# A change to a kernel

A Trainium2 kernel in raw Bass for eight cores. Each change is traced through the code before it is run; then its result is given, and at the end why.

## The inputs

The reference program's inputs, by name, type and shape, before any split over the cores:

~~~text
x: float32 [2, 1024, 256]
cond_1024: float32 [2, 256]
L0_cond_W: float32 [512, 512]
L0_cond_W_b: float32 [512]
L0_cond_U: float32 [512, 256]
L0_cond_U_b: float32 [256]
L0_attn_Wq: float32 [1024, 128]
L0_attn_Wk: float32 [256, 128]
L0_attn_Wv: float32 [256, 128]
L0_attn_Wo: float32 [256, 1024]
L0_attn_q_phase_angle: float32 [16]
L0_attn_alibi_log_slopes: float32 [16]
L0_cond2_W1: float32 [256, 256]
L0_cond2_b1: float32 [256]
L0_cond2_W2: float32 [256, 256]
L0_cond2_b2: float32 [256]
L0_ffn_Wg: float32 [8, 256]
L0_ffn_bg: float32 [8]
L0_ffn_W1: float32 [8, 64, 256]
L0_ffn_W2: float32 [8, 256, 64]
~~~

## The kernel

This version passes the check below. Parts that the changes do not touch are left out, as marked.

~~~python
from contextlib import ExitStack
import concourse.bass as bass
import numpy as np
from concourse import mybir
F32 = mybir.dt.float32
F16 = mybir.dt.float16
U32 = mybir.dt.uint32
I32 = mybir.dt.int32
ACT = mybir.ActivationFunctionType
ALU = mybir.AluOpType
AX = mybir.AxisListType
P = 128
B, T, D = 2, 1024, 256
CORES = 8
STRIPES = CORES // B
ROWS = T // STRIPES
KT = D // P
G3 = 3 * D
GT = G3 // P
WSCALE = 64.0
STEPS = 16
CHUNKS = T // STEPS
QUAD = 4
WARM = 4
AGREE = 2.0 ** -18
HEADS, GROUPS, HD = 16, 4, 64
REP = HEADS // GROUPS
INNER = HEADS * HD
IC = INNER // P
NB = T // P
KEY_CHUNKS = P // STEPS
QW = P // STRIPES
HALF_T = T // 2
SCORE_SCALE = HD ** -0.5
POS_SCALE = 16.0
PEAK_SCALE = 32.0
MASKED, MASK_STEP = -60000.0, 32.0
RING = 4
LAG = 3
ROUND = 1.5 * 2.0 ** 23
TURN = (6.28125, 0.0019340515136718750, 2 * np.pi - 6.28125 - 0.0019340515136718750)
PI_BELOW = 3.1415925
EXPERTS, RANK = 8, 64
ER = EXPERTS * RANK
MT = ER // P
QB = ROWS // P
FFN_SCALE = 2.0
TOK, POS = 0, 1
class Kept:
    pass
def build(nc, ins, out):
    with ExitStack() as ctx:
        def sb(name, shape, dt=F32):
            return ctx.enter_context(nc.sbuf_tensor(name, shape, dt))
# ... lines 55 to 82 left out
            attention_phase(nc, phase, ctx, out, kept)
def gru_phase(nc, ctx, sems, ins, kept):
    def sb(name, shape, dt=F32):
        return ctx.enter_context(nc.sbuf_tensor(name, shape, dt))
    def sem(name):
        return sems.enter_context(nc.semaphore(name))
    w_hi, w_lo = sb("w_hi", [P, 2 * KT, G3], F16), sb("w_lo", [P, 2 * KT, G3], F16)
    bias = sb("bias", [P, GT])
    scaled_bias = sb("scaled_bias", [P, GT])
    h0T = sb("h0T", [P, KT])
    xp_hi, xp_lo = sb("xp_hi", [P, GT, STEPS, CHUNKS], F16), sb("xp_lo", [P, GT, STEPS, CHUNKS], F16)
    wide = [P, KT, CHUNKS]
    starts = [sb(f"start{i}", wide) for i in range(4)]
    h32 = [sb(f"h32_{i}", wide) for i in range(2)]
    rh32, rh_hi, rh_lo = sb("rh32", wide), sb("rh_hi", wide, F16), sb("rh_lo", wide, F16)
    uh32, uh_hi, uh_lo = sb("uh32", wide), sb("uh_hi", wide, F16), sb("uh_lo", wide, F16)
    t32, t_hi, t_lo = sb("t32", wide), sb("t_hi", wide, F16), sb("t_lo", wide, F16)
    r_gate = sb("r_gate", wide)
    u_gate, u_not = [sb(f"u_gate{i}", wide) for i in range(2)], [sb(f"u_not{i}", wide) for i in range(2)]
    decay, miss, move = sb("decay", wide), sb("miss", wide), sb("move", wide)
    miss_sq = sb("miss_sq", [P, KT, CHUNKS - 1])
    worst = sb("worst", [P, 1])
    apart = sb("apart", [P, 1])
    ones = sb("ones", [P, 1])
    unsettled = sb("unsettled", [1, 1], I32)
    table_out = sb("table_out", [P, 1])
    angle, whole_turns = sb("angle", [P, HEADS]), sb("whole_turns", [P, HEADS])
    sin, half_sin, cos = sb("sin", [P, HEADS]), sb("half_sin", [P, HEADS]), sb("cos", [P, HEADS])
    slope, slope_rest = sb("slope", [P, HEADS]), sb("slope_rest", [P, HEADS])
    slope_part = sb("slope_part", [P, 3, HEADS], F16)
    wq_raw = sb("wq_raw", [P, HEADS, HD // 2, 2])
    wq_turned = sb("wq_turned", [P, HEADS, HD // 2, 2])
    even, odd = sb("even", [P, HEADS // 2, HD // 2]), sb("odd", [P, HEADS // 2, HD // 2])
    key_rows, ident_in_time, mask_q_in_time = sb("key_rows", [P, T], F16), sb("ident_in_time", [P, P], F16), sb("mask_q_in_time", [P, P], F16)
    wkv_raw = sb("wkv_raw", [P, 2, GROUPS * HD])
    c_bias = sb("c_bias", [P, 2, KT])
    c_sum, c_sig, c_h = sb("c_sum", [P, KT]), sb("c_sig", [P, KT]), sb("c_h", [P, KT])
# ... lines 120 to 123 left out
    banks = [ctx.enter_context(nc.psum_tensor(f"gru_bank{i}", [P, 512], F32)) for i in range(8)]
    r_bank, u_bank, c_bank, cand_bank, side_bank = banks[0:2], banks[2:4], banks[4:6], banks[6], banks[7]
    cand = cand_bank[:, 0:KT * CHUNKS].rearrange("p (k j) -> p k j", k=KT)
    x_in = [sem(f"x_in{c}") for c in range(2)]
# ... lines 128 to 137 left out
    start_set = sem("start_set")
    t_hi_set, t_lo_set, uh_hi_set, uh_lo_set = sem("t_hi_set"), sem("t_lo_set"), sem("uh_hi_set"), sem("uh_lo_set")
    rh_hi_set, rh_lo_set = sem("rh_hi_set"), sem("rh_lo_set")
    r_sum, u_sum, c_sum_set = sem("r_sum"), sem("u_sum"), sem("c_sum_set")
    r_set, u_set, c_set = sem("r_set"), sem("u_set"), sem("c_set")
    rh32_set, uh32_set, t32_set, h32_set = sem("rh32_set"), sem("uh32_set"), sem("t32_set"), sem("h32_set")
    decay_set = sem("decay_set")
    hist_hi_set, hist_lo_set = sem("hist_hi_set"), sem("hist_lo_set")
    moved, compared, counted = sem("moved"), sem("compared"), sem("counted")
    verdict = {name: sem(f"verdict_{name}") for name in ("pe", "act", "dve", "pool")}
    W_PARTS = (slice(0, 2 * D), slice(2 * D, G3))
    units = [(c, m) for c in range(2) for m in range(GT)]
    HALF_STEPS, HALF_CHUNKS = STEPS // 2, CHUNKS // 2
    R, U, C = 0, 1, 2
    LAYER_AT = 3
# ... lines 153 to 156 left out
    TURNED = 2
# ... lines 158 to 161 left out
    def in_blocks(state):
        return state.rearrange("p k (b j) -> p k b j", j=KEY_CHUNKS)
    def by_head(a, n):
        return a.rearrange("p (h a) -> p h a", a=1).broadcast_to((a.shape[0], a.shape[1], n))
    def sums(bank, l):
        return bank[(l // QUAD) % 2][:, :].rearrange("p (m q j) -> p m q j", m=KT, q=QUAD)[:, :, l % QUAD, :]
    def until_settled(engine, name, one_pass):
# ... lines 169 to 181 left out
    TABLES, REST, COND, LATE, KEYS = 16 * 2, 16 * 7, 16 * 2, 16 * 5, 16 * 3
# ... lines 183 to 220 left out
    def _(pool):
        G = nc.gpsimd
        done = 0
        def step(op):
            nonlocal done
            op.then_inc(prepared, 1)
            done += 1
            pool.wait_ge(prepared, done)
# ... lines 229 to 235 left out
        pool.wait_ge(bias_in, 16)
        G.tensor_scalar(scaled_bias[:, :], bias[:, :], WSCALE, None, ALU.mult).then_inc(bias_set, 1)
        step(G.memset(ones[:, :], 1.0))
        def x_high(c):
            pool.wait_ge(x_in[c], 16)
            at = slice(HALF_CHUNKS * c, HALF_CHUNKS * (c + 1))
            for k in range(KT):
                G.tensor_copy(xT_hi[:, k, :, at], xT[:, k, HALF_T * c:HALF_T * (c + 1)].rearrange("p (j l) -> p l j", l=STEPS)).then_inc(x_hi_set[c], 1)
# ... lines 244 to 248 left out
        def by_key(to, of):
            blocks = of.shape[1] // P
            step(G.tensor_copy(to.rearrange("p (b l j) -> p b l j", b=blocks, l=STEPS), of.rearrange("p (b j l) -> p b l j", b=blocks, l=STEPS)))
        def keys():
            pool.wait_ge(keys_in, KEYS)
            by_key(kept.ident_by_key[:, :], ident_in_time[:, :])
            by_key(kept.mask_q[:, :], mask_q_in_time[:, :])
            for g in range(GROUPS):
                by_key(kept.k_a[64:P, g, :], key_rows[64:P, :])
        def rotation():
            pool.wait_ge(wq_in, 16)
            for n in range(2):
                half = slice(HEADS // 2 * n, HEADS // 2 * (n + 1))
                raw, cos_w, sin_w = wq_raw[:, half, :, :], by_head(cos[:, half], HD // 2), by_head(sin[:, half], HD // 2)
                for x, first, second, op in ((0, cos_w, sin_w, ALU.subtract), (1, sin_w, cos_w, ALU.add)):
                    step(G.tensor_tensor(even[:, :, :], raw[:, :, :, 0], first, ALU.mult))
                    step(G.tensor_tensor(odd[:, :, :], raw[:, :, :, 1], second, ALU.mult))
                    step(G.tensor_tensor(wq_turned[:, half, :, x], even[:, :, :], odd[:, :, :], op))
                pool.sem_inc(rotated, 1)
# ... lines 268 to 297 left out
        def history():
            for q in range(STEPS):
                pool.wait_ge(hist_hi_set, q + 1)
                G.tensor_tensor(kept.hist_lo[:, :, :, q, :], in_blocks(h32[q % 2][:, :, :]), kept.hist_hi[:, :, :, q, :], ALU.subtract).then_inc(hist_lo_set, 1)
            pool.sem_inc(hist_hi_set, -STEPS)
# ... lines 303 to 305 left out
    def _(act):
        A = nc.scalar.activation
# ... lines 308 to 312 left out
        def weights_high(n, part):
            at = W_PARTS[part]
            act.wait_ge(w_in[n][part], 16)
            for k in range(KT * n, KT * (n + 1)):
                A(w_hi[:, k, at], w_raw[:, k, at], ACT.Copy, scale=WSCALE).then_inc(w_hi_set, 1)
        def x_high(c):
            act.wait_ge(x_in[c], 16)
            at = slice(HALF_CHUNKS * c, HALF_CHUNKS * (c + 1))
            for k in range(KT):
                A(xT_hi[:, k, :, at], xT[:, k, HALF_T * c:HALF_T * (c + 1)].rearrange("p (j l) -> p l j", l=STEPS), ACT.Copy).then_inc(x_hi_set[c], 1)
        act.wait_ge(angles_set, 1)
        A(sin[:, :], angle[:, :], ACT.Sin)
        A(half_sin[:, :], angle[:, :], ACT.Sin, scale=0.5).then_inc(sines_set, 1)
        act.wait_ge(slope_in, 16)
        A(slope[64:67, :], slope[64:67, :], ACT.Exp).then_inc(slope_exp_set, 1)
        act.wait_ge(bias_set, 1)
        A(table_out[:, :], scaled_bias[:, 0:1], ACT.Sigmoid)
        weights_high(0, 0)
        x_high(0)
# ... lines 332 to 338 left out
        def preparation():
            for j, (raw, hi, _) in enumerate(early):
                if j == 0:
                    act.wait_ge(tables_in, TABLES)
                if j >= TURNED:
                    act.wait_ge(rotated, j - TURNED + 1)
                A(hi, raw, ACT.Copy, scale=WSCALE)
                yield
                A(raw, raw, ACT.Copy, scale=WSCALE).then_inc(part_hi_set, 1)
                yield
            act.wait_ge(late_in, LATE)
            for raw, hi in late:
                A(hi, raw, ACT.Copy, scale=WSCALE)
                yield
                A(raw, raw, ACT.Copy, scale=WSCALE)
                yield
        def layer(n, to):
            if n == 0:
                act.wait_ge(small_in, 16)
            act.wait_ge(layer_sums, n + 1)
            for m in range(KT):
                if n == 0:
                    A(c_sum[:, m:m + 1], side_bank[:, m:m + 1], ACT.Identity, bias=c_bias[:, n, m:m + 1])
                last = A(to[:, m:m + 1], side_bank[:, m:m + 1], ACT.Sigmoid, bias=c_bias[:, n, m:m + 1])
            last.then_inc(layer_act, 1)
        def keep(q):
            act.wait_ge(h32_set, q + 1)
            A(kept.hist_hi[:, :, :, q, :], in_blocks(h32[q % 2][:, :, :]), ACT.Copy).then_inc(hist_hi_set, 1)
        def from_zero(l):
            act.wait_ge(u_sum, 1)
            A(u_not[0][:, :, :], sums(u_bank, l), ACT.Sigmoid, scale=-1 / WSCALE)
            act.wait_ge(c_sum_set, 1)
            A(cand, sums(c_bank, l), ACT.Tanh, scale=1 / WSCALE).then_inc(c_set, 1)
        def one_pass(first=0, beside=None, layers=None, kept_too=False):
            count, cold = STEPS - first, int(first > 0)
            if cold:
                from_zero(first)
            for q in range(cold, count):
                l = first + q
                act.wait_ge(r_sum, q + 1 - cold)
                A(r_gate[:, :, :], sums(r_bank, l), ACT.Sigmoid, scale=1 / WSCALE).then_inc(r_set, 1)
                act.wait_ge(u_sum, q + 1)
                A(u_not[q % 2][:, :, :], sums(u_bank, l), ACT.Sigmoid, scale=-1 / WSCALE)
                A(u_gate[q % 2][:, :, :], sums(u_bank, l), ACT.Sigmoid, scale=1 / WSCALE).then_inc(u_set, 1)
                act.wait_ge(c_sum_set, q + 1)
                A(cand, sums(c_bank, l), ACT.Tanh, scale=1 / WSCALE).then_inc(c_set, 1)
                if kept_too and q:
                    keep(q - 1)
                if beside is not None:
                    next(beside, None)
                if layers and q in layers:
                    layer(*layers[q])
            if kept_too:
                keep(count - 1)
            act.sem_inc(r_sum, cold - count)
            for counted_up in (u_sum, c_sum_set):
                act.sem_inc(counted_up, -count)
        work = preparation()
        one_pass(STEPS - WARM, work)
        one_pass(0, work)
        one_pass(0, work, {LAYER_AT + 5: (0, c_sig), LAYER_AT + 10: (1, kept.gate)})
        one_pass(0, work)
# ... lines 401 to 405 left out
    def _(dve):
        V = nc.vector
        def weights_low(n, part):
            at = W_PARTS[part]
            for k in range(KT * n, KT * (n + 1)):
                dve.wait_ge(w_hi_set, 2 * KT * n + KT * part + k % KT + 1)
                V.scalar_tensor_tensor(out=w_lo[:, k, at], in0=w_raw[:, k, at], scalar=WSCALE, in1=w_hi[:, k, at],
                                       op0=ALU.mult, op1=ALU.subtract).then_inc(w_split, 1)
        def x_low(c):
            for k in range(KT):
                dve.wait_ge(x_hi_set[c], k + 1)
                at = slice(HALF_CHUNKS * c, HALF_CHUNKS * (c + 1))
                V.tensor_tensor(xT_lo[:, k, :, at], xT[:, k, HALF_T * c:HALF_T * (c + 1)].rearrange("p (j l) -> p l j", l=STEPS),
                                xT_hi[:, k, :, at], ALU.subtract).then_inc(x_split, 1)
# ... lines 420 to 433 left out
            dve.wait_ge(xp_hi_set, n + 1)
            at = slice(HALF_STEPS * c, HALF_STEPS * (c + 1))
            V.scalar_tensor_tensor(out=xp_lo[:, m, at, :].rearrange("p l j -> p (l j)"), in0=banks[n % 8][:, :],
                                   scalar=scaled_bias[:, m:m + 1], in1=xp_hi[:, m, at, :].rearrange("p l j -> p (l j)"),
                                   op0=ALU.add, op1=ALU.subtract).then_inc(xp_split, 1)
        dve.wait_ge(start_set, 1)
        def warm_up():
            last = WARM - 1
            dve.wait_ge(c_set, 1)
            V.tensor_tensor(t_hi[:, :, :], cand, u_not[0][:, :, :], ALU.mult).then_inc(t_hi_set, 1)
            V.tensor_tensor(h32[0][:, :, :], cand, u_not[0][:, :, :], ALU.mult).then_inc(h32_set, 1)
            for q in range(1, WARM):
                before = h32[(q - 1) % 2][:, :, :]
                dve.wait_ge(h32_set, q)
                dve.wait_ge(r_set, q)
                V.tensor_tensor(rh_hi[:, :, :], r_gate[:, :, :], before, ALU.mult).then_inc(rh_hi_set, 1)
                dve.wait_ge(u_set, q)
                if q < last:
                    V.tensor_tensor(uh_hi[:, :, :], u_gate[q % 2][:, :, :], before, ALU.mult).then_inc(uh_hi_set, 1)
                V.tensor_tensor(uh32[:, :, :], u_gate[q % 2][:, :, :], before, ALU.mult).then_inc(uh32_set, 1)
                if q == last:
                    V.tensor_copy(t_hi[:, :, 0], h0T[:, :])
                dve.wait_ge(c_set, q + 1)
                if q < last:
                    V.tensor_tensor(t_hi[:, :, :], cand, u_not[q % 2][:, :, :], ALU.mult).then_inc(t_hi_set, 1)
                V.tensor_tensor(t32[:, :, :], cand, u_not[q % 2][:, :, :], ALU.mult).then_inc(t32_set, 1)
                dve.wait_ge(uh32_set, q)
                dve.wait_ge(t32_set, q)
                if q < last:
                    V.tensor_tensor(h32[q % 2][:, :, :], t32[:, :, :], uh32[:, :, :], ALU.add).then_inc(h32_set, 1)
            V.tensor_tensor(t_hi[:, :, 1:CHUNKS], t32[:, :, 0:CHUNKS - 1], uh32[:, :, 0:CHUNKS - 1], ALU.add).then_inc(t_hi_set, 1)
            V.tensor_tensor(starts[0][:, :, 1:CHUNKS], t32[:, :, 0:CHUNKS - 1], uh32[:, :, 0:CHUNKS - 1], ALU.add).then_inc(start_set, 1)
            dve.sem_inc(c_set, -WARM)
            for counted_up in (r_set, u_set, uh32_set, t32_set, h32_set):
                dve.sem_inc(counted_up, 1 - WARM)
            dve.wait_ge(start_set, 2)
        def steps(start, precise, with_decay=True, kept_too=False):
            last = STEPS - 1
            for q in range(STEPS):
                before = h32[(q - 1) % 2][:, :, :] if q else start[:, :, :]
                if q:
                    dve.wait_ge(h32_set, q)
                dve.wait_ge(r_set, q + 1)
                V.tensor_tensor(rh_hi[:, :, :], r_gate[:, :, :], before, ALU.mult).then_inc(rh_hi_set, 1)
                if precise:
                    V.tensor_tensor(rh32[:, :, :], r_gate[:, :, :], before, ALU.mult).then_inc(rh32_set, 1)
                    dve.wait_ge(rh32_set, q + 1)
                    V.tensor_tensor(rh_lo[:, :, :], rh32[:, :, :], rh_hi[:, :, :], ALU.subtract).then_inc(rh_lo_set, 1)
                dve.wait_ge(u_set, q + 1)
                if q < last:
                    V.tensor_tensor(uh_hi[:, :, :], u_gate[q % 2][:, :, :], before, ALU.mult).then_inc(uh_hi_set, 1)
                V.tensor_tensor(uh32[:, :, :], u_gate[q % 2][:, :, :], before, ALU.mult).then_inc(uh32_set, 1)
                if precise and q < last:
                    dve.wait_ge(uh32_set, q + 1)
                    V.tensor_tensor(uh_lo[:, :, :], uh32[:, :, :], uh_hi[:, :, :], ALU.subtract).then_inc(uh_lo_set, 1)
                if with_decay and q:
                    if q > 1:
                        dve.wait_ge(decay_set, q - 1)
                    V.tensor_tensor(decay[:, :, :], decay[:, :, :] if q > 1 else u_gate[0][:, :, :], u_gate[q % 2][:, :, :], ALU.mult).then_inc(decay_set, 1)
                dve.wait_ge(c_set, q + 1)
                not_u = u_not[q % 2][:, :, :]
                if q < last:
                    V.tensor_tensor(t_hi[:, :, :], cand, not_u, ALU.mult).then_inc(t_hi_set, 1)
                V.tensor_tensor(t32[:, :, :], cand, not_u, ALU.mult).then_inc(t32_set, 1)
                dve.wait_ge(uh32_set, q + 1)
                dve.wait_ge(t32_set, q + 1)
                if precise and q < last:
                    V.tensor_tensor(t_lo[:, :, :], t32[:, :, :], t_hi[:, :, :], ALU.subtract).then_inc(t_lo_set, 1)
                if kept_too and q >= 2:
                    dve.wait_ge(hist_lo_set, q - 1)
                V.tensor_tensor(h32[q % 2][:, :, :], t32[:, :, :], uh32[:, :, :], ALU.add).then_inc(h32_set, 1)
            dve.wait_ge(h32_set, STEPS)
        def take_off(precise):
            for counted_up in (r_set, u_set, c_set, h32_set, uh32_set, t32_set):
                dve.sem_inc(counted_up, -STEPS)
            if precise:
                dve.sem_inc(rh32_set, -STEPS)
        ends = h32[(STEPS - 1) % 2]
        moves = 0
        def correct(was, now, precise):
            nonlocal moves
            V.tensor_tensor(miss[:, :, 0:CHUNKS - 1], ends[:, :, 0:CHUNKS - 1], was[:, :, 1:CHUNKS], ALU.subtract).then_inc(moved, 1)
            dve.wait_ge(decay_set, STEPS - 1)
            dve.wait_ge(moved, moves + 1)
            for k in range(KT):
                V.tensor_tensor_scan(move[:, k, 1:CHUNKS], decay[:, k, 0:CHUNKS - 1], miss[:, k, 0:CHUNKS - 1], 0.0, ALU.mult, ALU.add).then_inc(moved, 1)
            dve.wait_ge(moved, moves + 1 + KT)
            V.tensor_tensor(t_hi[:, :, :], was[:, :, :], move[:, :, :], ALU.add).then_inc(t_hi_set, 1)
            V.tensor_tensor(now[:, :, :], was[:, :, :], move[:, :, :], ALU.add).then_inc(moved, 1)
            moves += 2 + KT
            dve.wait_ge(moved, moves)
            if precise:
                V.tensor_tensor(t_lo[:, :, :], now[:, :, :], t_hi[:, :, :], ALU.subtract).then_inc(t_lo_set, 1)
            dve.sem_inc(decay_set, 1 - STEPS)
        def compare():
            V.tensor_tensor(miss[:, :, 0:CHUNKS - 1], ends[:, :, 0:CHUNKS - 1], starts[-1][:, :, 1:CHUNKS], ALU.subtract).then_inc(compared, 1)
            dve.wait_ge(compared, 1)
            V.tensor_tensor(miss_sq[:, :, :], miss[:, :, 0:CHUNKS - 1], miss[:, :, 0:CHUNKS - 1], ALU.mult).then_inc(compared, 1)
            dve.wait_ge(compared, 2)
            V.tensor_reduce(worst[:, :], miss_sq[:, :, :].rearrange("p k j -> p (k j)"), AX.X, ALU.max).then_inc(compared, 1)
            dve.wait_ge(compared, 3)
            V.tensor_scalar(apart[:, :], worst[:, :], AGREE ** 2, None, ALU.is_gt).then_inc(counted, 1)
            dve.sem_inc(compared, -3)
        def conclude():
            dve.wait_ge(hist_lo_set, STEPS)
            dve.sem_inc(hist_lo_set, -STEPS)
            take_off(True)
            dve.wait_ge(verdict["dve"], 1)
            dve.sem_inc(verdict["dve"], -1)
            V.tensor_copy(unsettled[:, :], side_bank[0:1, 0:1]).then_inc(verdict["dve"], 1)
            dve.wait_ge(verdict["dve"], 1)
            for name in ("pe", "act", "pool"):
                dve.sem_inc(verdict[name], 1)
        def last_pass():
            steps(starts[-1], True, with_decay=False, kept_too=True)
            compare()
            conclude()
        def again():
            V.tensor_copy(starts[-1][:, :, 1:CHUNKS], ends[:, :, 0:CHUNKS - 1]).then_inc(compared, 1)
            dve.wait_ge(compared, 1)
            V.tensor_copy(t_hi[:, :, :], starts[-1][:, :, :]).then_inc(compared, 1)
            dve.wait_ge(compared, 2)
            dve.sem_inc(compared, -2)
            V.tensor_tensor(t_lo[:, :, :], starts[-1][:, :, :], t_hi[:, :, :], ALU.subtract).then_inc(t_lo_set, 1)
            dve.sem_inc(t_hi_set, 1)
            last_pass()
        warm_up()
        for i, (precise, next_precise) in enumerate(((False, False), (False, True), (True, True))):
            steps(starts[i], precise)
            take_off(precise)
            correct(starts[i], starts[i + 1], next_precise)
        last_pass()
        until_settled(dve, "dve", again)
    @block.tensor
    def _(pe):
        MM = nc.tensor.matmul
        def keep_warm(count):
            for _ in range(count):
                MM(banks[0][0:HD, 0:GROUPS * HD], kept.v_hi[:, 0, 0, HD:2 * HD], kept.v_hi[:, 0, :, HD:2 * HD], start=True, stop=True)
        pe.wait_ge(warm_set, 1)
        pe.wait_ge(x_in[0], 16)
        keep_warm(24)
        for n, (c, m) in enumerate(units):
            if n >= 8:
                pe.wait_ge(xp_split, n - 7)
            cols, at = slice(P * m, P * (m + 1)), slice(HALF_STEPS * c, HALF_STEPS * (c + 1))
            for half in x_hi_set:
                pe.wait_ge(half, KT)
            for i, (w, x) in enumerate(((w_hi, xT_hi), (w_lo, xT_hi), (w_hi, xT_lo))):
                for k in range(KT):
                    pe.wait_ge(w_split if i == 1 else w_hi_set, KT * (m >= 2 * KT) + k + 1)
                    if i == 2:
                        pe.wait_ge(x_split, 2 * KT)
                    mm = MM(banks[n % 8][:, :], w[:, k, cols], x[:, k, at, :].rearrange("p l j -> p (l j)"), start=(k == 0 and i == 0), stop=(k == KT - 1 and i == 2))
            mm.then_inc(xp_sums, 1)
        pe.wait_ge(w_hi_set, 4 * KT)
        pe.wait_ge(w_split, 4 * KT)
        pe.wait_ge(ident_in, 32)
        pe.wait_ge(xp_split, len(units))
        def input_parts(quad, inputs):
            for g, bank in enumerate((r_bank, u_bank, c_bank)):
                for m in range(KT):
                    for i, xp in enumerate(inputs):
                        yield MM(bank[quad % 2][:, 256 * m:256 * (m + 1)], kept.ident16[:, :], xp[:, KT * g + m, QUAD * quad:QUAD * (quad + 1), :],
                                 start=(m == 0 and i == 0), stop=True, skip_group_check=True)
        def products(bank, l, g, of, weights):
            dst = sums(bank, l)
            for k in range(KT):
                for w in weights:
                    for m in range(KT):
                        mm = MM(dst[:, m, :], w[:, KT + k, g * D + m * P:g * D + (m + 1) * P], of[:, k, :],
                                start=False, stop=True, skip_group_check=True)
            return mm
        def take(work, count):
            for _, _mm in zip(range(count), work):
                pass
        def one_pass(precise, inputs=(xp_hi, xp_lo), first=0, beside=iter(())):
            both = (w_hi, w_lo) if precise else (w_hi,)
            count, cold = STEPS - first, int(first > 0)
            share = -(-KT * GT // 2 * len(inputs) // QUAD)
            for n, mm in enumerate(input_parts(first // QUAD, inputs)):
                if cold and n == 2 * KT * len(inputs) - 1:
                    mm.then_inc(u_sum, 1)
            if cold:
                mm.then_inc(c_sum_set, 1)
            ahead = iter(())
            for q in range(cold, count):
                l = first + q
                if l % QUAD == 0:
                    ahead = input_parts(l // QUAD + 1, inputs) if l + QUAD < STEPS else iter(())
                if q > cold:
                    pe.wait_ge(uh_hi_set, q - cold)
                    products(r_bank, l, R, uh_hi, both)
                    products(u_bank, l, U, uh_hi, both)
                    if precise:
                        pe.wait_ge(uh_lo_set, q)
                        products(r_bank, l, R, uh_lo, (w_hi,))
                        products(u_bank, l, U, uh_lo, (w_hi,))
                pe.wait_ge(t_hi_set, q + 1 - cold)
                mm = products(r_bank, l, R, t_hi, both)
# ... lines 634 to 636 left out
                mm.then_inc(r_sum, 1)
                mm = products(u_bank, l, U, t_hi, both)
                if precise:
                    mm = products(u_bank, l, U, t_lo, (w_hi,))
                mm.then_inc(u_sum, 1)
                take(ahead, share // 2)
# ... lines 643 to 651 left out
            pe.sem_inc(rh_hi_set, cold - count)
            pe.sem_inc(uh_hi_set, 1 + cold - count)
            if precise:
                for counted_up in (t_lo_set, rh_lo_set):
                    pe.sem_inc(counted_up, -count)
                pe.sem_inc(uh_lo_set, 1 - count)
        def layers():
            for _ in range(LAYER_AT):
                yield
            for n, (w, rhs) in enumerate(((c1T, h0T), (c2T, c_h))):
                if n == 0:
                    pe.wait_ge(cond_in, COND)
                    pe.wait_ge(h0_in, 16)
                else:
                    yield
                    pe.wait_ge(layer_h, 1)
                for m in range(KT):
                    for k in range(KT):
                        mm = MM(side_bank[:, m:m + 1], w[:, k, P * m:P * (m + 1)], rhs[:, k:k + 1],
                                start=(m == 0 and k == 0), stop=True, skip_group_check=True)
                        if m == k == KT - 1:
                            mm.then_inc(layer_sums, 1)
                        yield
        def check():
            pe.wait_ge(counted, 1)
            pe.sem_inc(counted, -1)
            MM(side_bank[0:1, 0:1], apart[:, :], ones[:, :], start=True, stop=True).then_inc(verdict["dve"], 1)
        def last_pass():
            one_pass(True)
            check()
# ... lines 682 to 685 left out
        one_pass(True)
        keep_warm(8)
        check()
        keep_warm(8)
        until_settled(pe, "pe", last_pass)
def attention_phase(nc, ctx, sems, out, kept):
    def sb(name, shape, dt=F32):
        return ctx.enter_context(nc.sbuf_tensor(name, shape, dt))
    def sem(name):
        return sems.enter_context(nc.semaphore(f"att_{name}"))
# ... lines 696 to 717 left out
    LOW_ROW = 32
# ... lines 719 to 723 left out
    banks = [ctx.enter_context(nc.psum_tensor(f"att_bank{i}", [P, 512], F32)) for i in range(8)]
# ... lines 725 to 727 left out
    def by_tile(bank, tiles):
        return bank[:, 0:P * tiles].rearrange("p (m q) -> p m q", m=tiles)
    mine_sums, mine_set = sem("mine_sums"), sem("mine_set")
    late_split = sem("late_split")
    LATE_PARTS = 1 + IC + 2 * KT + MT
# ... lines 733 to 744 left out
    HALF_NB = NB // 2
    tiles = [(g, half, kb) for g in range(GROUPS) for half in range(2) for kb in range(HALF_NB * (half + 1))]
    PER_GROUP = len(tiles) // GROUPS
    sides = [("k", 0, 0), ("q", 0, 0), ("k", 0, 1), ("v", 0, 0), ("v", 1, 0), ("q", 1, 0), ("v", 2, 0), ("v", 3, 0),
             ("k", 1, 0), ("k", 1, 1), ("q", 2, 0), ("q", 3, 0)]
    AHEAD = 4
    SIDE_AT = {0: 4, 2: 5, 4: 6, 5: 7, 7: 8, 8: 9, 10: 10, PER_GROUP + 8: 11}
    SIDE_AT_TILE = {j: t for t, j in SIDE_AT.items()}
    SIDE_BANK = [4, 5, 6, 7, 5, 6, 7, 6, 7, 6, 7, 4]
    PARTS = {"k": 2, "q": 2, "v": 1}
    parts_before = [sum(PARTS[kind] for kind, _, _ in sides[:j]) for j in range(len(sides) + 1)]
    copies_before = [sum(kind != "v" for kind, _, _ in sides[:j]) for j in range(len(sides) + 1)]
    def bank_before(j):
        return max((i for i in range(j) if SIDE_BANK[i] == SIDE_BANK[j]), default=None)
    def needs(g, half):
        return max([sides.index(("k", g // 2, c)) for c in range(half + 1)] + [sides.index(("q", g, 0))])
    maxima = [(g, qb, c) for g in range(GROUPS) for qb in range(NB) for c in range(qb // HALF_NB + 1)]
    PER_MAX = 3 * HALF_NB
# ... lines 763 to 769 left out
    for g in range(1, GROUPS):
        beside[PER_GROUP * (g - 1) + (9 if g == 1 else 8)].append(("row", 2 * g))
        beside[PER_GROUP * g + 2].append(("row", 2 * g + 1))
    turns = before_tiles + [op for ops in beside for op in ops]
    HALF_USED = [HALF_NB, PER_GROUP]
    def max_width(i):
        _, qb, c = maxima[i]
        return min(HALF_T, P * (qb + 1 - HALF_NB * c))
    def first_block(t):
        _, half, kb = tiles[t]
        return max(0, kb - HALF_NB * half)
    def tile_view(buffer, t):
        return buffer[:, 0:P * (HALF_NB - first_block(t))]
    def head_view(bank):
        return bank.rearrange("p (b h i) -> p h b i", b=HALF_NB, h=REP)
    def block_view(columns):
        return columns.rearrange("p (b i) -> p b i", i=QW)
    FIRST_PACK, SECOND_PACK, FIRST_HIGH, SECOND_HIGH, FIRST_LOW, SECOND_LOW = 6, 2, 1, 8, 2, 9
    block = ctx.enter_context(nc.Block())
    @block.sync
    def _(sp):
        for q in range(QB):
            sp.wait_ge(out_set, q + 1)
            sp.dma_start(out.rearrange("(m p) t -> p m t", p=P)[:, :, P * q:P * (q + 1)], outT[:, :, P * q:P * (q + 1)]).then_inc(stored, 16)
        sp.wait_ge(stored, 16 * QB)
    @block.gpsimd
    def _(pool):
        G = nc.gpsimd
        def outputs_low(g, half):
            at = slice(P * half, P * (half + 1))
            pool.wait_ge(att_hi_set, 2 * g + half + 1)
            G.tensor_tensor(att_lo[:, 2 * g:2 * g + 2, at], att[:, 2 * g:2 * g + 2, at], att_hi[:, 2 * g:2 * g + 2, at], ALU.subtract
                            ).then_inc(att_split, 1)
        def low_parts():
            parts = [(kept.wg_raw, kept.wg_hi, kept.wg_lo, slice(0, KT), slice(0, EXPERTS))]
            parts += [(kept.wo_raw, kept.woT_hi, kept.woT_lo, slice(c, c + 1), slice(0, D)) for c in range(IC)]
            parts += [(kept.w1_raw, kept.w1_hi, kept.w1_lo, slice(k, k + 1), slice(256 * n, 256 * (n + 1))) for k in range(KT) for n in range(2)]
            parts += [(kept.w2_raw, kept.w2T_hi, kept.w2T_lo, slice(m, m + 1), slice(0, D)) for m in range(MT)]
            for raw, hi, lo, row, at in parts:
                yield G.tensor_tensor(lo[:, row, at], raw[:, row, at], hi[:, row, at], ALU.subtract).then_inc(late_split, 1)
        LATE_FROM = 8
        late = low_parts()
        for t in range(len(tiles)):
# ... lines 813 to 816 left out
            G.tensor_tensor(tile_view(probs_lo[r], t), tile_view(probs[r], t), tile_view(probs_hi[r], t), ALU.subtract
                            ).then_inc(probs_split, 1)
            if g and n in (FIRST_LOW, SECOND_LOW):
                outputs_low(g - 1, (FIRST_LOW, SECOND_LOW).index(n))
            elif t >= LATE_FROM:
# ... lines 822 to 825 left out
    def _(act):
        A = nc.scalar.activation
        A(table_out[:, :], ident[:, 0:1], ACT.Exp)
        def side_high(j):
# ... lines 830 to 832 left out
            if kind == "v":
                A(v_hi[:, 2 * n:2 * n + 2, :, 0:HD], bank[:, :].rearrange("p (a g d) -> p a g d", a=2, g=GROUPS), ACT.Copy,
                  scale=1 / WSCALE).then_inc(side_hi, 1)
            else:
                for e in range(2):
                    rows = bank[HD * e:HD * (e + 1), :]
                    if kind == "k":
                        A(k_a[0:HD, 2 * n + e, HALF_T * c:HALF_T * (c + 1)], rows, ACT.Copy, scale=1 / WSCALE).then_inc(side_hi, 1)
                    else:
                        A(q_a[0:HD, n, :, e:REP:2, :], rows.rearrange("p (b a i) -> p b a i", a=2, b=NB), ACT.Copy,
                          scale=1 / WSCALE).then_inc(side_hi, 1)
        def row(i):
            g, half = divmod(i, 2)
            act.wait_ge(row_turned, i + 1)
            A(q_a[96:97, g, HALF_NB * half:HALF_NB * (half + 1), :, :].rearrange("p b h i -> p (b h i)"),
              m_bank[turns.index(("row", i)) % 2][0:1, :], ACT.Copy).then_inc(row_set, 1)
        def pack(g, half):
            act.wait_ge(probs_used, PER_GROUP * g + HALF_USED[half])
            if g:
                act.wait_ge(share_set, 2 * (2 * (g - 1) + half + 1))
            for b in range(2):
                A(prob_sums[half][HD * b:HD * (b + 1), :, :].rearrange("p e (c i) -> p e c i", i=QW),
                  head_view(o_bank[g % 2][half][HD:P, :])[:, 2 * b:2 * b + 2, :, :], ACT.Copy).then_inc(sums_packed, 1)
        def outputs_high(g, half):
            at = slice(P * half, P * (half + 1))
            act.wait_ge(att_set, 4 * (2 * g + half + 1))
            A(att_hi[:, 2 * g:2 * g + 2, at], att[:, 2 * g:2 * g + 2, at], ACT.Copy).then_inc(att_hi_set, 1)
# ... lines 860 to 862 left out
        for t in range(len(tiles)):
# ... lines 864 to 867 left out
            tile = tile_view(s_bank[t % 2], t)
            A(tile_view(probs[r], t), tile, ACT.Exp, scale=SCORE_SCALE)
            A(tile_view(probs_hi[r], t), tile, ACT.Exp, scale=SCORE_SCALE).then_inc(probs_set, 1)
            if t in SIDE_AT:
                side_high(SIDE_AT[t])
            if g and n == SECOND_PACK:
                pack(g - 1, 1)
            if g and n in (FIRST_HIGH, SECOND_HIGH):
                outputs_high(g - 1, (FIRST_HIGH, SECOND_HIGH).index(n))
            if n == FIRST_PACK:
# ... lines 878 to 885 left out
        def hidden_of(q):
            act.wait_ge(h_sums, q + 1)
            A(hidden[:, q, :, :], by_tile(h_bank[q], MT), ACT.Gelu, scale=1 / WSCALE).then_inc(h_set, 1)
        for q in range(QB):
            at = slice(P * q, P * (q + 1))
# ... lines 891 to 893 left out
        act.wait_ge(margin_set, 1)
        A(tanh[:, :], margin[:, :], ACT.Tanh, scale=0.5).then_inc(tanh_set, 1)
        hidden_of(1)
        act.wait_ge(weight_turned, 1)
# ... lines 898 to 902 left out
    def _(dve):
        V = nc.vector
# ... lines 905 to 908 left out
        def side_low(j):
# ... lines 910 to 912 left out
            for e in range(PARTS[kind]):
# ... lines 914 to 916 left out
                elif kind == "k":
                    to, of, high = k_b[0:HD, 2 * n + e, at], bank[HD * e:HD * (e + 1), :], k_a[0:HD, 2 * n + e, at]
                else:
                    to, of, high = (q_b[HD:P, n, :, e:REP:2, :],
                                    bank[HD * e:HD * (e + 1), :].rearrange("p (b a i) -> p b a i", a=2, b=NB),
                                    q_a[0:HD, n, :, e:REP:2, :])
                V.scalar_tensor_tensor(out=to, in0=of, scalar=1 / WSCALE, in1=high, op0=ALU.mult, op1=ALU.subtract).then_inc(side_lo, 1)
            if kind == "k":
                V.tensor_copy(k_b[HD:P, 2 * n:2 * n + 2, at], k_a[0:HD, 2 * n:2 * n + 2, at]).then_inc(side_copied, 1)
            elif kind == "q":
                V.tensor_copy(q_b[0:HD, n, :, :, :], q_a[0:HD, n, :, :, :]).then_inc(side_copied, 1)
        def maximum(i):
            g, qb, c = maxima[i]
            dve.wait_ge(peak_sums, i + 1)
            V.tensor_reduce(peak[:, c, g, qb:qb + 1], m_bank[turns.index(("max", i)) % 2][:, 0:max_width(i)], AX.X, ALU.max).then_inc(peak_done, 1)
        def peaks(i):
            g, half = divmod(i, 2)
            blocks = slice(HALF_NB * half, HALF_NB * (half + 1))
            dve.wait_ge(peak_done, max_before[i + 1])
            if half:
                V.tensor_tensor(peak_late[:, g, :], peak[:, 0, g, blocks], peak[:, 1, g, blocks], ALU.max).then_inc(peak_joined, 1)
                dve.wait_ge(peak_joined, g + 1)
            V.tensor_scalar(peak16[:, g, blocks], peak_late[:, g, :] if half else peak[:, 0, g, blocks], -1 / PEAK_SCALE, None, ALU.mult
                            ).then_inc(peak_set, 1)
        def take(ops):
            for op, i in ops:
                if op == "max":
                    maximum(i)
                    if i + 1 in max_before:
                        peaks(max_before.index(i + 1) - 1)
# ... lines 947 to 972 left out
        def outputs_low(half):
            c, at = 2 * GROUPS - 2, slice(P * half, P * (half + 1))
            dve.wait_ge(att_hi_set, c + half + 1)
            V.tensor_tensor(att_lo[:, c:c + 2, at], att[:, c:c + 2, at], att_hi[:, c:c + 2, at], ALU.subtract).then_inc(last_split, 1)
        def residual(q):
            at = slice(P * q, P * (q + 1))
            dve.wait_ge(y_sums, q + 1)
            V.scalar_tensor_tensor(out=x1T[:, :, at], in0=by_tile(y_bank[q], KT), scalar=1 / WSCALE, in1=kept.x_rows[:, :, at],
                                   op0=ALU.mult, op1=ALU.add).then_inc(x1_set, 1)
            dve.wait_ge(x1_set, q + 1)
            for m in range(KT):
                V.tensor_scalar(fT[:, m, at], x1T[:, m, at], kept.gate[:, m:m + 1], None, ALU.mult).then_inc(f_set, 1)
        def gated_low(q):
            at = slice(P * q, P * (q + 1))
            dve.wait_ge(f_hi_set, q + 1)
            V.tensor_tensor(f_lo[:, :, at], fT[:, :, at], f_hi[:, :, at], ALU.subtract).then_inc(f_split, 1)
# ... lines 989 to 996 left out
        V.scalar_tensor_tensor(out=logits[:, :, :], in0=l_bank[:, 0:QB * EXPERTS].rearrange("p (q e) -> p q e", q=QB), scalar=1 / WSCALE,
                               in1=kept.bg_wide[:, :].rearrange("p (a e) -> p a e", a=1).broadcast_to((P, QB, EXPERTS)),
                               op0=ALU.mult, op1=ALU.add).then_inc(router, 1)
# ... lines 1000 to 1041 left out
    def _(pe):
# ... lines 1043 to 1068 left out
        def bank_of(turn_no):
            if turn_no >= 2:
                kind, i = turns[turn_no - 2]
                pe.wait_ge(*((peak_done, i + 1) if kind == "max" else (row_set, i + 1)))
            return m_bank[turn_no % 2]
        def maximum(i):
            g, qb, c = maxima[i]
            if i % PER_MAX in (0, HALF_NB):
                pe.wait_ge(side_hi, parts_before[needs(g, qb // HALF_NB) + 1])
            dst, width = bank_of(turns.index(("max", i))), max_width(i)
            masked = c == qb // HALF_NB
            mm = MM(dst[:, 0:width], q_a[0:67, g, qb, :, :].rearrange("p h i -> p (h i)"), k_a[0:67, g, HALF_T * c:HALF_T * c + width],
                    start=True, stop=True, skip_group_check=True)
            if masked:
                mm = MM(dst[:, width - P:width], big_ident[:, :], kept.mask_q[:, :], start=False, stop=True, skip_group_check=True)
            mm.then_inc(peak_sums, 1)
        def row(i):
            g, half = divmod(i, 2)
            pe.wait_ge(peak_set, i + 1)
            dst = bank_of(turns.index(("row", i)))
            for b in range(HALF_NB):
                qb = HALF_NB * half + b
                mm = MM(dst[0:1, P * b:P * (b + 1)], peak16[:, g, qb:qb + 1], ident16[:, :],
                        start=b == 0, stop=True, skip_group_check=True)
            mm.then_inc(row_turned, 1)
# ... lines 1094 to 1110 left out
        def use(t):
# ... lines 1112 to 1117 left out
            if kb == 0 and g:
                pe.wait_ge(side_lo, parts_before[max(j for j, i in enumerate(SIDE_BANK) if i == 4 + 2 * (g % 2) + half and SIDE_AT_TILE.get(j, 0) <= t) + 1])
            pe.wait_ge(probs_split, t + 1)
            dst = o_bank[g % 2][half][:, P * first_block(t):]
# ... lines 1122 to 1124 left out
        def outputs(g, q):
            at = slice(P * q, P * (q + 1))
            pe.wait_ge(*((att_split, 2 * g + q + 1) if g < GROUPS - 1 else (last_split, q + 1)))
            for m in range(KT):
                for c in (2 * g, 2 * g + 1):
                    for i, (w, a) in enumerate(((kept.woT_hi, att_hi), (kept.woT_lo, att_hi), (kept.woT_hi, att_lo))):
                        mm = MM(by_tile(y_bank[q], KT)[:, m, :], w[:, c, P * m:P * (m + 1)], a[:, c, at],
                                start=(g == 0 and m == 0 and c == 0 and i == 0), stop=True, skip_group_check=True)
            if g == GROUPS - 1:
                mm.then_inc(y_sums, 1)
# ... lines 1135 to 1149 left out
        def take(ops):
            for op, i in ops:
                (maximum if op == "max" else row)(i)
        def keep_warm(count, bank=s_bank[1]):
            for _ in range(count):
                MM(bank[0:HD, 0:GROUPS * HD], v_hi[:, 0, 0, HD:2 * HD], v_hi[:, 0, :, HD:2 * HD], start=True, stop=True)
# ... lines 1156 to 1211 left out
_INS = {"xT": (D, T), "xT_rows": (D, ROWS), "cond": (P, KT), "W": (2 * D, 2 * D), "U": (2 * D, D), "gru_bias": (P, GT),
# ... lines 1213 to 1217 left out
def build_program(nc):
    ins = {name: nc.dram_tensor(f"in_{name}", shape, F32, kind="ExternalInput").ap() for name, shape in _INS.items()}
    ins |= {name: nc.dram_tensor(f"in_{name}", shape, F16, kind="ExternalInput").ap() for name, shape in _INS16.items()}
    out = nc.dram_tensor("outT", (D, ROWS), F32, kind="ExternalOutput").ap()
    build(nc, ins, out)
def constants():
    key_rows = np.zeros((P - HD, T), np.float16)
    key_rows[0:3] = POS_SCALE * np.arange(T)
    key_rows[32] = PEAK_SCALE
    spread = np.zeros((64, ER), np.float16)
    for row in (0, 32):
        spread[row:row + EXPERTS] = np.repeat(np.eye(EXPERTS), RANK, axis=1)
    return {"ident": np.eye(P, dtype=np.float32), "ident16": np.eye(P, dtype=np.float16),
            "big_ident": (MASK_STEP * np.eye(P)).astype(np.float16), "key_rows": key_rows, "spread": spread,
            "expert_no": np.arange(EXPERTS, dtype=np.float32).reshape(1, EXPERTS)}
def stripe_constants(s):
    queries, keys = STRIPES * np.arange(QW) + s, np.arange(P)
    mask = np.where(keys[None, :] > queries[:, None], MASKED, 0.0).astype(np.float16)
    return {"mask_q": np.tile(mask, (REP, 1)), "mask_k": np.ascontiguousarray(mask.T),
            "stripe_is": (np.arange(STRIPES) == s).astype(np.float32).reshape(1, STRIPES)}
# ... lines 1238 to 1255 left out
    for core in range(CORES):
# ... lines 1257 to 1261 left out
    for core in range(CORES):
# ... lines 1263 to 1266 left out
~~~

## The check

Each version is built for the chip and then run in the instruction-level simulator with its race detector on. The run must end, and the outputs must be finite and agree with the reference within bounds. A version can fail by a data race, a semaphore race, a deadlock, NaN or inf, wrong values, a read of memory that it has not written, or a refusal by the build. The simulator fills memory that was never written with NaN and refuses most reads of bytes that still belong to an earlier tile.

## Change 1, to the kernel above

~~~diff
--- before.py
+++ after.py
@@ -486,10 +486,6 @@
                 if precise and q < last:
                     dve.wait_ge(uh32_set, q + 1)
                     V.tensor_tensor(uh_lo[:, :, :], uh32[:, :, :], uh_hi[:, :, :], ALU.subtract).then_inc(uh_lo_set, 1)
-                if with_decay and q:
-                    if q > 1:
-                        dve.wait_ge(decay_set, q - 1)
-                    V.tensor_tensor(decay[:, :, :], decay[:, :, :] if q > 1 else u_gate[0][:, :, :], u_gate[q % 2][:, :, :], ALU.mult).then_inc(decay_set, 1)
                 dve.wait_ge(c_set, q + 1)
                 not_u = u_not[q % 2][:, :, :]
                 if q < last:
@@ -502,6 +498,10 @@
                 if kept_too and q >= 2:
                     dve.wait_ge(hist_lo_set, q - 1)
                 V.tensor_tensor(h32[q % 2][:, :, :], t32[:, :, :], uh32[:, :, :], ALU.add).then_inc(h32_set, 1)
+                if with_decay and q:
+                    if q > 1:
+                        dve.wait_ge(decay_set, q - 1)
+                    V.tensor_tensor(decay[:, :, :], decay[:, :, :] if q > 1 else u_gate[0][:, :, :], u_gate[q % 2][:, :, :], ALU.mult).then_inc(decay_set, 1)
             dve.wait_ge(h32_set, STEPS)
         def take_off(precise):
             for counted_up in (r_set, u_set, c_set, h32_set, uh32_set, t32_set):
@@ -572,7 +572,7 @@
                 MM(banks[0][0:HD, 0:GROUPS * HD], kept.v_hi[:, 0, 0, HD:2 * HD], kept.v_hi[:, 0, :, HD:2 * HD], start=True, stop=True)
         pe.wait_ge(warm_set, 1)
         pe.wait_ge(x_in[0], 16)
-        keep_warm(24)
+        keep_warm(36)
         for n, (c, m) in enumerate(units):
             if n >= 8:
                 pe.wait_ge(xp_split, n - 7)
~~~

### Trace

1. Hunks in order.
 - Hunk 1, `steps()` on VectorE: removes the `with_decay` block that stood between the `uh32`/`uh_lo` group and `dve.wait_ge(c_set, q + 1)`. It touches `decay`, `u_gate[0]`, `u_gate[q % 2]` and `decay_set`.
 - Hunk 2: puts the same block after `V.tensor_tensor(h32[q % 2]...)`, the last work of trip q. The wait `decay_set >= q - 1` moves with it.
 - Hunk 3, TensorE: `keep_warm(24)` becomes `keep_warm(36)`. It writes `banks[0][0:64, 0:256]` and reads `kept.v_hi`.

2. Values of the moved block.
 - q=0 does nothing. q=1 forms `u_gate[0] * u_gate[1]` with no decay wait. q=2 waits `decay_set >= 1` and multiplies by `u_gate[0]`, which now holds step 2's gate. q=15 waits for 14 and raises the count to 15.
 - `correct` waits `decay_set, STEPS - 1`, which is 15, then applies `1 - STEPS`, back to 0. The counts are unchanged. Operands stay SBUF F32 on VectorE, `[128, 2, 64]`, so legality is unchanged.

3. Question: who overwrites the `u_gate` slots, and when? ScalarE in `one_pass` has two slots. Trip q writes `u_gate[q % 2]` after `act.wait_ge(r_sum, q + 1 - cold)` and `act.wait_ge(u_sum, q + 1)`. With `cold = 0`, trip 2 rewrites `u_gate[0]` once `r_sum >= 3` and `u_sum >= 3`.

4. What raises these to 3? TensorE at q=2 waits `uh_hi_set >= 2` and `t_hi_set >= 3`, then issues the R and U products and increments.
 - At the start of a pass with decay `t_hi_set` has one increment, from `warm_up` or `correct`. Trips 0 and 1 of `steps` give the second and third. So the gate is the `t_hi` instruction of VectorE trip 1, with `uh_hi` of trip 1 before it.
 - The first pass is not precise, so the `if precise` waits add nothing there.

5. VectorE order in trip 1.
 - Before the change: `rh_hi`, `uh_hi`, `uh32`, decay(1), wait `c_set >= 2`, `t_hi`, `t32`, `h32`. Decay(1) stood in front of the `t_hi` whose increment lets TensorE go on. The Trainium skill's PSUM page says VectorE's queue is strict FIFO, so the read of `u_gate[0]` stood ahead of that signal.
 - After the change: `rh_hi`, `uh_hi`, `uh32`, `t_hi`, `t32`, waits on `uh32_set` and `t32_set`, `h32`, decay(1). The signal leaves before decay(1) is issued.

6. Question: does another edge hold ScalarE's trip 2 until decay(1) has read?
 - ScalarE's earlier trip 1 waits `c_sum_set >= 2`, the candidate sum for that trip, which must precede `c_set >= 2` and so `t_hi` of trip 1. It cannot depend on decay(1).
 - In trip 2, `act.wait_ge(c_sum_set, q + 1)` stands after the `u_gate` write.
 - `keep` is the ScalarE call waiting on `h32_set`, and runs only when `kept_too`; the early passes call `one_pass(0, work)` without it.
 - `preparation` waits on `tables_in`, `rotated` and `late_in`, none raised by VectorE's decay.
 - `decay_set` is waited on by VectorE alone in the printed lines.
 - So ScalarE's write of `u_gate[0]` for step 2 and VectorE's read of `u_gate[0]` by decay(1) have no order. Both follow `t_hi` of trip 1 on independent engines.

7. Middle trip, q=7: decay(7) reads `u_gate[1]`, which ScalarE rewrites at trip 9 after `t_hi` of trip 8. Decay(7) precedes that `t_hi` in VectorE's queue. However, the wait `decay_set >= 7` formerly stood in front of trip 8's `t_hi` and now follows it. Queue position remains, which may be weaker, but the sure exposure is q=1, because only it reads the older slot.

8. Last trip, q=15: the next pass's gates need `t_hi` from `correct`, issued after `dve.wait_ge(decay_set, STEPS - 1)`. The old pass's reads are complete by then, so the pass boundary closes. `last_pass` uses `with_decay=False`, so it is not affected.

9. Hunk 3: twelve more matmuls after `warm_set` and `x_in[0]`, into `banks[0]`, with `start=True`. Unit 0 then opens `banks[0]` with `start=(k == 0 and i == 0)` on the same engine; the TensorE page says matmuls start and complete in program order. VectorE's read of `banks[0]` waits for `xp_hi_set`, after the sums of unit 0. No new operand or bank appears, so this closes.

10. Weighing: counts, hang and legality close. The open fault is in the first full pass, trip 1: decay(1) reads `u_gate[0]` while ScalarE's trip 2 may already be replacing it. If the replacement wins, the value in `decay` is also wrong, but the missing order is met first on every schedule. The forecast is a data race in SBUF on `u_gate0`.

Verdict before the run: it fails with a data race (chance of passing: 4 in 100).

### Result

The version failed with a data race.

~~~text
RaceCondition: Single-core race (core 0)
WRITE(u_gate0) without proper synchronization with prior op READ(u_gate0) which is DVE instruction #61, but this WRITE is only synchronized with DVE instructions through #58.
Prior Instruction I-1261 : DVE TensorTensor out=[dt.float32@decay_set:[[128, 128], [1, 128]]] in=[dt.float32@u_gate0_set:[[128, 128], [1, 128]], dt.float32@u_gate1_set:[[128, 128], [1, 128]]] op=AluOpType.mult  update:S[decay_set]++1
Current Instruction I-444 : ACT Activation out=[dt.float32@u_gate0_set:[[128, 128], [1, 128]]] in=[dt.float32@gru_bank2_set+128:[[512, 128], [256, 2], [1, 64]], 0, 0.015625, 0] func=ActivationFunctionType.Sigmoid  update:S[u_set]++1
~~~

## Trying a fix

Steps 5 and 6 found it: DVE #61 (I-1261) is decay(1), and #58, three instructions earlier, is trip 1's `t_hi`. I-444 rewrites `u_gate0` knowing only that one. The first product must precede `t_hi`; later products read only the newer slot and may stay late.

~~~diff
--- before.py
+++ after.py
@@ -487,4 +487,6 @@
                     dve.wait_ge(uh32_set, q + 1)
                     V.tensor_tensor(uh_lo[:, :, :], uh32[:, :, :], uh_hi[:, :, :], ALU.subtract).then_inc(uh_lo_set, 1)
+                if with_decay and q == 1:
+                    V.tensor_tensor(decay[:, :, :], u_gate[0][:, :, :], u_gate[1][:, :, :], ALU.mult).then_inc(decay_set, 1)
                 dve.wait_ge(c_set, q + 1)
                 not_u = u_not[q % 2][:, :, :]
@@ -499,8 +501,7 @@
                     dve.wait_ge(hist_lo_set, q - 1)
                 V.tensor_tensor(h32[q % 2][:, :, :], t32[:, :, :], uh32[:, :, :], ALU.add).then_inc(h32_set, 1)
-                if with_decay and q:
-                    if q > 1:
-                        dve.wait_ge(decay_set, q - 1)
-                    V.tensor_tensor(decay[:, :, :], decay[:, :, :] if q > 1 else u_gate[0][:, :, :], u_gate[q % 2][:, :, :], ALU.mult).then_inc(decay_set, 1)
+                if with_decay and q > 1:
+                    dve.wait_ge(decay_set, q - 1)
+                    V.tensor_tensor(decay[:, :, :], decay[:, :, :], u_gate[q % 2][:, :, :], ALU.mult).then_inc(decay_set, 1)
             dve.wait_ge(h32_set, STEPS)
         def take_off(precise):
~~~

Decay(1) again stands ahead of trip 1's `t_hi`, which gates the rewrite of `u_gate[0]` in trip 2. For q from 2 to 15, the late product reads one slot, whose rewrite follows `t_hi` of trip q+1 or, at the end, of `correct`. There are still 15 increments, and no buffer is added. The remaining risk is a fault elsewhere that the first one hid, such as in the 36 warming matmuls; none shows in the printed lines. Chance of passing: 95 in 100.

The patched version passed the check.

The run confirms that products 2 to 15 may stand after `h32` with two slots, while the first precedes `t_hi`. It cures the race in the check (the patched version was not run on a chip) and gives up the late place of one product in 15 per pass. "knowing only that one" is false: the message orders the write with VectorE instructions "through #58". The 36 warming matmuls ran only together with the moved block.

## Why change 1 failed

The rule comes from the message: a write by one engine must be synchronized with another engine's prior read of the same bytes. With two slots and the waits as they stand, in a pass that is not precise the slot read one trip late meets this only if the read stands before the `t_hi` whose increment lets TensorE raise the sums for the rewrite. The "must precede" of the fix holds in that sense: a ScalarE wait that counts the read's own increment would also order the pair. The passing kernel met this by place on VectorE's in-order queue. The Trainium skill's overview calls unsynchronized access to the same memory a real hazard, so a chip could read the wrong gate; whether its timing would lose the old one was not tested.

The trace in hindsight. Steps 4 to 6 decided the case and hold, and the message confirms their pair and the missing edge. Step 4's "one increment" at the start of a pass rests on a `t_hi_set` decrement that is not printed. Step 9 rests on left-out lines for what raises `xp_hi_set`. Step 7's doubt about queue position alone is answered by the patched version: its products from q=2 on stand late, read slots of two, and pass with queue order before the next trip's `t_hi`. Neither run settles anything about the chip. The trace named no second fault, and none showed once the first was mended.

To carry over. When a read of a rotating buffer is moved later on its engine's queue, check whether it still stands before the increment that lets the other engine rewrite that slot, or whether another wait orders the rewrite after it, above all for a trip that reads the previous trip's slot.
